# A change to a kernel

A Trainium2 kernel in raw Bass. Each change is traced through the code before it is run; then its result is given, and at the end why.

## The inputs

From the reference program:

~~~python
kernel_name = 'mk_prb_d1_jaxref_r8_cb12b9'
~~~

The reference program's inputs, by name, type and shape:

~~~text
L0_attn_x: float32 [2, 1024, 128]
L0_attn_wq: float32 [128, 1024]
L0_attn_wk_down: float32 [128, 64]
L0_attn_wv_down: float32 [128, 64]
L0_attn_wk_up: float32 [32, 128]
L0_attn_wv_up: float32 [32, 128]
L0_attn_wo: float32 [1024, 128]
L0_ffn_Wqkv: float32 [6, 128, 3072]
L0_ffn_q_scale: float32 [6, 64]
L0_ffn_k_scale: float32 [6, 64]
L0_ffn_Wo: float32 [6, 1024, 128]
L0_ffn_ln_g: float32 [6, 128]
L0_ffn_ln_b: float32 [6, 128]
L0_ffn_W1: float32 [6, 128, 682]
L0_ffn_b1: float32 [6, 682]
L0_ffn_W2: float32 [6, 341, 128]
L0_ffn_b2: float32 [6, 128]
~~~

## The kernel

This version passes the check below. Parts that the changes do not touch are left out, as marked.

~~~python
from contextlib import ExitStack
import numpy as np
import concourse.bass as bass
from concourse import mybir
F32 = mybir.dt.float32
F32R = mybir.dt.float32r
BF16 = mybir.dt.bfloat16
ALU = mybir.AluOpType
ACT = mybir.ActivationFunctionType
AXX = mybir.AxisListType.X
AXXY = mybir.AxisListType.XY
P = 128
B, T, D = 2, 1024, 128
NT = T // P
TILES = B * NT
GH, KV, GD, LAT = 8, 2, 128, 32
REP = GH // KV
G_SCALE = float(GD) ** -0.5
DEPTH, LH, LD, WIN = 6, 16, 64, 32
HALF = LD // 2
HD = LH * LD
NP = LH // 2
NW = P // WIN
QK_SCALE = 8.0
FF = int(D * 4 * 2 / 3)
FJ = [(0, 128), (128, 128), (256, FF - 256)]
CH = 512
NC = B * T // CH
NEG = -1.0e30
C_SH, C_ID, C_LAST, C_CAUS, C_1, C_MASK = 0, 1, 128, 160, 288, 289
C_N = C_MASK + 2 * 64
# ... lines 32 to 37 stand in the diff
STEPS = DEPTH * TILES + 11
NSTEP = B * KV * (NT // 2) * REP
# ... lines 40 to 46 stand in the diff
    c[:, C_ID:C_ID + P] = np.eye(P)
    c[:, C_1] = 1.0
# ... lines 49 to 51 left out
    first = inside & ((i[:, None] >= WIN) | (k >= WIN))
# ... lines 53 to 61 left out
    scale = np.power(base[None, :], power[:, None])
    cos, sin = np.cos(freqs), np.sin(freqs)
    eight = f(QK_SCALE)
    tabs = [cos / scale, cos / scale, -sin / scale, sin / scale,
            eight * cos * scale, eight * cos * scale, -sin * scale * eight, sin * scale * eight]
    tabs = np.concatenate(tabs, axis=1).astype(f).reshape(NT, P, 4 * LD).transpose(1, 0, 2)
    return c, np.ascontiguousarray(tabs)
def build(nc, x, wqT, wkd4, wvd, wkuT, wvuT, wo, wqk, wvo, w1, w2, par, sca, cst_d, tab_d, out):
    ctx = ExitStack()
    with ctx:
        def sb(name, shape, dtype=F32):
            return ctx.enter_context(nc.sbuf_tensor(name, shape, dtype))
        def sem(name):
            return ctx.enter_context(nc.semaphore(name))
        cst = sb("cst", [P, C_N])
# ... lines 77 to 83 stand in the diff
        qkraw = sb("qkraw", [P, 2, HD])
        w1w = sb("w1w", [P, B * T], F32R)
        W1H, W1L = w1w[:, 0:2 * FF], w1w[:, 2 * FF:4 * FF]
        W1 = sb("W1", [P, 2 * FF])
        W2 = sb("W2", [P, 2, 3, D])
# ... lines 89 to 99 stand in the diff
        ident = cst[:, C_ID:C_ID + P]
        caus = cst[:, C_CAUS:C_CAUS + P]
# ... lines 102 to 105 left out
        small = sb("small", [P, 512])
# ... lines 107 to 109 left out
        rs = small[:, 64:64 + 7 * 33].rearrange("p (k n) -> p k n", k=7)
        rin = small[:, 370:436].rearrange("p (i n) -> p i n", i=2)
        nmax = small[:, 328:344]
        den = small[:, 344:360]
        st6 = small[:, 360:366]
# ... lines 115 to 133 stand in the diff
        gptL = [arena[:, o:o + REP * NT * P].rearrange("p (h k t) -> p h k t", h=REP, k=NT) for o in (0, 13056)]
        gptS = [arena[:, o:o + REP * NT // 2 * P].rearrange("p (h k t) -> p h k t", h=REP, k=NT // 2) for o in (6144, 11008)]
        X = arena[:, 4096:6144].rearrange("p (b t) -> p b t", b=B)
# ... lines 137 to 151 left out
        def bk(i):
            return banks[:, 512 * i:512 * i + 512]
        def two(i):
            return banks[:, 512 * i:512 * i + 1024]
        def halves(i):
            return two(i).rearrange("p (o k t) -> p k o t", o=2, k=NP)
        s = {}
        for n in ("gw_mm ln_xT wvo_mm gL_mm gS_mm gA_mm gB_mm gC_mm gK_mm gQ_mm gV_mm gX_mm gy_mm go_mm "
                  "gw_cp x_init wvo_cp gK_up gQ_up graw va_cp gL_exp gS_exp gA_cp grc_cp "
                  "st_bn st_ag st_eps ln_x0 rs_0 ln_mr gK_lo gQ_lo gL_max gS_max gB_cp gC_cp grec gy_n g_add "
# ... lines 162 to 177 stand in the diff
        def after(eng, name, n):
            if n > 0:
                eng.wait_ge(s[name], n)
# ... lines 181 to 183 left out
        def is_tile(G):
            return 0 <= G <= LAST_TILE
        def chunk_at(G, lag):
            c = (G - lag) // 4
            return c if (G - lag) % 4 == 0 and 0 <= c < DEPTH * NC else None
# ... lines 189 to 191 left out
        def columns(c):
            b, t0 = divmod(c % NC * CH, T)
# ... lines 194 to 217 left out
        for it in range(B * KV - 1):
# ... lines 219 to 233 left out
        def _(sp):
# ... lines 235 to 270 left out
            def place_queries(it, z):
# ... lines 272 to 277 left out
                for h in range(REP):
                    for o, part in ((0, stH), (1, stL), (2, stH), (3, stL)):
                        sp.dma_start(gQ[h][LAT * o:LAT * (o + 1), CH * z:CH * (z + 1)].bitcast(F32), part[LAT * h:LAT * (h + 1), :].bitcast(F32))\
                          .then_inc(gQ_in[h], 16)
# ... lines 282 to 288 stand in the diff
            load_w2(1)
            load_par(0)
            load_par(1)
            sp.wait_ge(s["wk_L"], 1)
            sp.wait_ge(s["wq_L"], 1)
            sp.dma_start(WVO0, wvo[0]).then_inc(wvo_in, 16)
# ... lines 295 to 301 stand in the diff
                    sp.wait_ge(s["wk_L"], l + 1)
                    sp.wait_ge(s["wq_L"], l + 1)
# ... lines 304 to 312 left out
                if n == 3 and l + 1 < DEPTH:
                    sp.wait_ge(s["tab"], 8 * l + 8)
                    load_scales(l + 1)
                if n == 10 and 0 < l and l + 1 < DEPTH:
                    sp.wait_ge(s["f_mm"], NC * l)
                    load_w2(l + 1)
# ... lines 319 to 325 stand in the diff
            sp.wait_ge(out_in, 16 * NC)
        @block.gpsimd
        def _(pool):
            pool.memset(xs[:, :, 0:1], 0.0).then_inc(s["zeroed"], 1)
            pool.memset(zrow[:, :], 0.0).then_inc(s["zeroed"], 1)
            def rounded(w, wH, name):
# ... lines 332 to 340 stand in the diff
                pool.tensor_tensor(xsL[:, b, t0:t0 + CH], xs[:, b, t0:t0 + CH], xsH[:, b, t0:t0 + CH], ALU.subtract)\
                    .then_inc(s["xs_L"], 1)
# ... lines 343 to 349 left out
            def shifted(c):
                b, t0 = divmod(c * CH, T)
                pool.wait_ge(s["x_init"], c + 1)
                x = columns(c)
                pool.tensor_copy(xs[0:64, b, t0:t0 + CH], x[0:64, :]).then_inc(s["xs"], 1)
                pool.wait_ge(s["zeroed"], 2)
                pool.wait_ge(s["xs"], 2 * c + 1)
                pool.tensor_copy(xs[64:128, b, t0 + 1:t0 + 1 + CH], x[64:128, :]).then_inc(s["xs"], 1)
                pool.wait_ge(s["xs"], 2 * c + 2)
            def upper_first(c):
                b, t0 = divmod(c * CH, T)
                pool.wait_ge(s["xs"], 2 * c + 2)
                rounded(xs[:, b, t0:t0 + CH], xsH[:, b, t0:t0 + CH], "xs_H")
            def lower_weights(l, z, nameH, nameL):
                pool.wait_ge(s[nameH], l + 1)
                pool.tensor_tensor(qkL[:, z, :], qkraw[:, z, :], qkH[:, z, :], ALU.subtract).then_inc(s[nameL], 1)
# ... lines 366 to 368 left out
            for z, (upper, lower) in enumerate((("wk_H", "wk_L"), ("wq_H", "wq_L"))):
                rounded(qkraw[:, z, :], qkH[:, z, :], upper)
                lower_weights(0, z, upper, lower)
# ... lines 372 to 378 stand in the diff
                pool.wait_ge(s["gK_lo"], 2 * it + z + 1)
            def split_queries(it, z):
# ... lines 381 to 385 left out
                pool.tensor_tensor(stL, raw[1], stH, ALU.subtract).then_inc(s["gQ_lo"], 1)
# ... lines 387 to 393 left out
            for c in range(2):
# ... lines 395 to 401 stand in the diff
            def over(a, k):
                return a.rearrange("p (h o) -> p h o", o=1).to_broadcast([P, LH, k])
# ... lines 404 to 415 left out
            def scale_probs(k):
                if is_tile(k):
# ... lines 418 to 420 left out
                    pool.tensor_tensor(p, p, d, ALU.mult).then_inc(s["p_nrm"], 1)
            def rotate_keys(k):
                if is_tile(k):
                    pool.wait_ge(s["k_s"], k + 1)
                    pool.tensor_tensor(kc, kc, ks, ALU.add).then_inc(s["k_add"], 1)
            def rotate_queries(k):
# ... lines 427 to 446 stand in the diff
                        pool.wait_ge(s["k_ss"], k + 1)
                        pool.wait_ge(s["q_ss"], k + 1)
                    after(pool, "ln_eps", k - 3)
                    after(pool, "rk", k)
                    pool.tensor_scalar(rs[:, 0, :], rin[:, k % 2, :], 1e-24, None, ALU.max).then_inc(s["r_cl"], 1)
                    pool.wait_ge(s["r_cl"], k + 1)
                    pool.tensor_scalar(rs[:, 1, :].bitcast(mybir.dt.int32), rs[:, 0, :].bitcast(mybir.dt.int32), -0.5,
                                       float(0x5F3759DF), ALU.mult, ALU.add).then_inc(s["r_y0"], 1)
# ... lines 455 to 464 left out
                    pool.tensor_tensor(rs[:, 4, :], rs[:, 1, :], rs[:, 6, :], ALU.mult).then_inc(s["rk"], 1)
# ... lines 466 to 469 left out
                    pool.tensor_tensor(heads(kc), heads(kc), over(rs[:, 4, 0:LH], LD), ALU.mult).then_inc(s["k_nrm"], 1)
# ... lines 471 to 474 left out
                    pool.tensor_tensor(heads(qc), heads(qc), over(rs[:, 4, LH:2 * LH], LD), ALU.mult).then_inc(s["q_nrm"], 1)
# ... lines 476 to 486 left out
            def shifted_lower(c):
                if c is not None and c < (DEPTH - 1) * NC:
                    lower_shifted(c + NC)
# ... lines 490 to 499 stand in the diff
                next_key_weights(G)
# ... lines 501 to 506 left out
        def _(act):
# ... lines 508 to 510 left out
            def columns_in(g4, bank):
                b, t0 = divmod(4 * g4, NT)
                act.activation(X[:, b, P * t0:P * (t0 + 4)], bk(bank), ACT.Copy).then_inc(s["x_init"], 1)
# ... lines 514 to 516 left out
            def unit_out(unit):
                kind, n, z = unit
                bank = bank_of(unit)
# ... lines 520 to 526 stand in the diff
                if kind == "Q":
                    act.wait_ge(s["gQ_mm"], 2 * n + z + 1)
                    if n == 0:
                        for h in range(REP * z):
                            act.wait_ge(gQ_in[h], 64)
                        act.activation(stH, bk(bank), ACT.Copy).then_inc(s["gQ_up"], 1)
# ... lines 533 to 545 left out
            def shifted(c, x):
                b, t0 = divmod((c % NC) * CH, T)
# ... lines 548 to 614 left out
            def square_queries(k):
                if is_tile(k):
                    act.wait_ge(s["q_mm"], k + 1)
                    after(act, "q_ss", k)
                    act.activation(sqq, two(0), ACT.Square).then_inc(s["q_sq"], 1)
            def next_query_upper(k):
                if is_tile(k) and k % TILES == TILES - 1 and k < LAST_TILE:
                    act.wait_ge(s["q_mm"], k + 1)
                    upper_weights(k // TILES + 1, 1, "wq_H")
# ... lines 624 to 632 stand in the diff
                    after(act, "s_mm", k)
                    act.activation(qT.rearrange("p k (o t) -> p k o t", o=2), halves(2), ACT.Copy).then_inc(s["qT_cp"], 1)
            def copy_probs(k):
                if is_tile(k):
                    act.wait_ge(s["pt_mm"], k + 1)
                    after(act, "o_mm", k)
# ... lines 639 to 646 stand in the diff
            def copy_values_upper(k):
                if is_tile(k):
                    copy_values(k, 1)
            def mask_scores(k):
                if is_tile(k):
                    mask = masks[0 if tile_at(k)[1] == 0 else 1].rearrange("p (e k) -> p e k", e=1).to_broadcast([P, LH, 64])
                    act.wait_ge(s["v_cp0"], k + 1)
                    act.wait_ge(s["v_cp1"], k + 1)
# ... lines 655 to 661 stand in the diff
                    folded_upper(k // TILES + 1, 0)
            def next_folded_upper(k):
                if is_tile(k) and k % TILES == TILES - 1 and k < LAST_TILE:
                    folded_upper(k // TILES + 1, 1)
            def exponentials(k):
                if is_tile(k):
                    act.wait_ge(s["s_sub"], k + 1)
                    act.activation(prob[:, k % 2, :], prob[:, k % 2, :], ACT.Exp).then_inc(s["s_exp"], 1)
            def copy_layer(c):
                if c is not None and c < (DEPTH - 1) * NC:
                    act.wait_ge(s["xT_mm"], c + 1)
                    shifted(c + NC, bk(XT_BANK))
            def copy_columns(k):
# ... lines 675 to 684 stand in the diff
                    after(act, "rk", k)
                    act.activation(rs[:, 5, :], rs[:, 3, :], ACT.Ln).then_inc(s["y_ln"], 1)
                    act.wait_ge(s["y_ln"], k + 1)
                    act.activation(rs[:, 6, :], rs[:, 5, :], ACT.Exp, scale=-0.5).then_inc(s["y_exp"], 1)
                    if k == LAST_TILE + 4:
                        act.preload_act_table_set("gelu_and_others")
            def gelu(c, j):
                if c is not None:
                    m = FJ[j][1]
# ... lines 694 to 702 stand in the diff
                act.wait_ge(par_in[l % 2], 16 * (l // 2) + 16)
                for j in range(3):
                    after(act, f"a_mm{j}", NC * l)
                act.activation(W1H[:, :], W1[:, :], ACT.Copy, scale=parv[:, l % 2, V_G:V_G + 1]).then_inc(s["w1_H"], 1)
# ... lines 707 to 713 left out
            act.wait_ge(s["ones"], 2)
            for G in range(STEPS):
                next_key_upper(G)
# ... lines 717 to 723 stand in the diff
                copy_keys(G - 1)
# ... lines 725 to 729 left out
                next_folded_lower(G - 1)
                mask_scores(G - 1)
# ... lines 732 to 740 stand in the diff
                x, h, y, q = (w[:, k, 0:n] for k in range(4))
                dve.tensor_scalar(h, x, -0.5, None, ALU.mult).then_inc(s[name], 1)
                dve.tensor_scalar(y.bitcast(mybir.dt.int32), x.bitcast(mybir.dt.int32), -0.5, float(0x5F3759DF),
                                  ALU.mult, ALU.add).then_inc(s[name], 1)
                for k in range(3):
                    dve.wait_ge(s[name], count + 3 * k + 2)
                    dve.tensor_tensor(q, y, y, ALU.mult).then_inc(s[name], 1)
# ... lines 748 to 752 left out
            def moments_of(b):
# ... lines 754 to 761 left out
                dve.tensor_scalar(rs[:, 0, NT * b:NT * (b + 1)], gag[:, NT * b:NT * (b + 1), 1], 1e-5, None, ALU.add).then_inc(s["st_eps"], 1)
                dve.wait_ge(s["st_eps"], b + 1)
# ... lines 764 to 770 stand in the diff
                dve.wait_ge(s["gQ_up"], 2 * it + z + 1)
                dve.tensor_tensor(stL, bk(bank), stH, ALU.subtract).then_inc(s["gQ_lo"], 1)
# ... lines 773 to 827 left out
                    peak_short(t + 1)
# ... lines 829 to 837 stand in the diff
                return a.rearrange("p (h z k) -> p h z k", h=LH, z=2)[:, :, ::-1, :]
# ... lines 839 to 887 left out
            def maxima(k):
                if is_tile(k):
                    dve.wait_ge(s["s_mm"], k + 1)
                    dve.reduce_max(nmax[:, :], two(4).rearrange("p (h k) -> p h k", h=LH), AXX).then_inc(s["s_max"], 1)
            def subtract(k):
                if is_tile(k):
                    after(dve, "pt_mm", k - 1)
                    dve.wait_ge(s["s_max"], k + 1)
                    dve.tensor_tensor(prob[:, k % 2, :].rearrange("p (z h c) -> p z h c", z=2, h=LH),
# ... lines 897 to 911 stand in the diff
                    dve.wait_ge(s["ln_ag"], k + 1)
                    dve.wait_ge(s["r_cl"], k + 3)
                    dve.tensor_scalar(rin[:, k % 2, 32:33], ag[:, k % 2, 1:2], 1e-5, None, ALU.add).then_inc(s["ln_eps"], 1)
            def w1_lower(l):
                dve.wait_ge(s["w1_H"], l + 1)
                dve.scalar_tensor_tensor(W1L[:, :], W1[:, :], parv[:, l % 2, V_G:V_G + 1], W1H[:, :], ALU.mult,
                                         ALU.subtract).then_inc(s["w1_L"], 1)
            def gated(c, j):
                if c is not None:
                    m = FJ[j][1]
# ... lines 922 to 928 stand in the diff
                    biases(c // NC + 1)
# ... lines 930 to 940 left out
            cosine_keys(0)
# ... lines 942 to 962 stand in the diff
                next_w1_lower(ahead_at(G, 13))
# ... lines 964 to 969 left out
        def _(pe):
            def mm(o, l, r, start=True, stop=True):
                return pe.matmul(o, l, r, start=start, stop=stop)
            pe.wait_ge(lat_wq, 32)
            for kv in range(KV):
                for h in range(REP):
                    ins = mm(bk(6)[:, P * kv + LAT * h:P * kv + LAT * (h + 1)], gwqT[:, kv * REP + h, :], gwku)
            ins.then_inc(s["gw_mm"], 1)
            pe.wait_ge(c_in, 16)
            def input_columns(g4, bank):
                for k in range(4):
                    ins = pe.transpose(bk(bank)[:, P * k:P * k + P], Xt[:, 4 * g4 + k, :], ident)
# ... lines 982 to 985 left out
            def unit_in(unit):
# ... lines 987 to 999 left out
                if kind == "V":
                    pe.wait_ge(lat_w, 48)
                    pe.wait_ge(s["x_init"], 2 * n + 2)
                    for t in range(NT):
                        ins = mm(o[:, 2 * LAT * t:2 * LAT * (t + 1)], X[:, n, P * t:P * (t + 1)], gwv)
# ... lines 1005 to 1010 left out
            freed = {}
# ... lines 1012 to 1014 left out
            def products(l, r):
# ... lines 1016 to 1018 left out
                for q in range(4):
                    for o in range(2):
# ... lines 1021 to 1027 stand in the diff
                for j in range(3):
                    after(pe, f"gl{j}", NC * l)
                    after(pe, f"h{j}", NC * l)
                claim(7)
                for k in range(6):
                    j0, m = FJ[k % 3]
                    at = j0 + FF * (k // 3)
                    ins = mm(bk(7)[0:m, k:k + 1], W1[:, at:at + m], parv[:, l % 2, V_B:V_B + 1])
                ins.then_inc(s["b1_mm"], 1)
                freed[7] = ("b1", l + 1)
            def projected(k, z):
                b, i = tile_at(k)
                xH, xL = xsH[:, b, P * i:P * (i + 1)], xsL[:, b, P * i:P * (i + 1)]
                claim(0, 1)
                for h in range(2):
# ... lines 1043 to 1045 left out
                    ins = mm(bk(h), xL, qkH[:, z, c0:c1], False, True)
                return ins
            def project_keys(k):
                if is_tile(k):
                    pe.wait_ge(s["xs_L"], k // 4 + 1)
                    pe.wait_ge(s["wk_L"], k // TILES + 1)
                    projected(k, 0).then_inc(s["k_mm"], 1)
                    freed[0] = freed[1] = ("k_s", k + 1)
            def score_row(o, it, h, i):
                n = (i + 1) * P
# ... lines 1056 to 1062 stand in the diff
                if t == 0:
                    pe.wait_ge(s["x_init"], 2)
                if t == 0:
                    pe.wait_ge(s["gmask"], 2)
                if p == 0 and h == 0:
                    pe.wait_ge(s["gK_lo"], 2 * it + 2)
# ... lines 1069 to 1076 left out
            def turn(unit, src, nb):
                o = bk(bank_of(unit))
                pe.wait_ge(s[vacated(unit)[0]], vacated(unit)[1])
                for k in range(nb):
                    ins = pe.transpose(o[:, P * k:P * (k + 1)], src[:, P * k:P * (k + 1)], ident)
# ... lines 1082 to 1166 left out
            def transposes(src):
                claim(2, 3)
                for k in range(NP):
                    for o in range(2):
                        r = slice(64 * o, 64 * o + 64)
                        ins = pe.transpose(bk(2 + o)[:, 64 * k:64 * (k + 1)], src[r, P * k:P * (k + 1)], ident[r, r])
# ... lines 1173 to 1183 left out
            def transpose_queries(k):
                if is_tile(k):
                    pe.wait_ge(s["q_nrm"], k + 1)
                    transposes(qc).then_inc(s["qT_mm"], 1)
                    freed[2] = freed[3] = ("qT_cp", k + 1)
            def transpose_probs(k):
                if is_tile(k):
# ... lines 1191 to 1220 stand in the diff
                if is_tile(k):
                    values(k, 0)
            def values_upper(k):
                if is_tile(k):
                    values(k, 1)
# ... lines 1226 to 1233 stand in the diff
                        for m in range(NQ):
                            for w in range(NW):
                                ins = pe.matmul(bk(PV_BANK)[WIN * w:WIN * (w + 1), 0:D], ptile[:, NQ * z + m, WIN * w:WIN * (w + 1)],
                                                block_of(k, w - 1 + z)[:, D * m:D * (m + 1)],
                                                start=(z, m) == (0, 0), stop=(z, m) == (1, NQ - 1), skip_group_check=True)
                    ins.then_inc(s["o_mm"], 1)
# ... lines 1240 to 1246 left out
            def ln_columns(k):
                if is_tile(k):
# ... lines 1249 to 1272 stand in the diff
                    for j in range(3):
                        pe.wait_ge(s[f"h{j}"], c + 1)
                    claim(DN_BANK)
                    for t in range(4):
                        for j in range(3):
                            m = FJ[j][1] + (j == 2)
                            ins = mm(bk(DN_BANK)[:, P * t:P * (t + 1)], gl[j][0:m, P * t:P * (t + 1)], W2[0:m, c // NC % 2, j, :], j == 0, j == 2)
# ... lines 1280 to 1284 left out
            def layer_columns(c):
                if c is not None and c < (DEPTH - 1) * NC:
                    pe.wait_ge(s["x_new"], c + 1)
                    claim(XT_BANK)
                    for k in range(4):
                        ins = pe.transpose(bk(XT_BANK)[:, P * k:P * (k + 1)], Xt[:, c % NC * 4 + k, :], ident)
                    ins.then_inc(s["xT_mm"], 1)
                    freed[XT_BANK] = ("xs", 2 * (c + NC) + 2)
            for G in range(STEPS):
# ... lines 1294 to 1304 left out
                up_value(chunk_at(G, 12), 1)
                next_products_lower(G - 2)
# ... lines 1307 to 1317 stand in the diff
_OUT = ("out_0_dram", (B, T, D))
def kernel(L0_attn_x, L0_attn_wq, L0_attn_wk_down, L0_attn_wv_down, L0_attn_wk_up, L0_attn_wv_up, L0_attn_wo,
# ... lines 1320 to 1338 left out
    cst, tabs = shape_constants()
    ins = {
        "x": a(L0_attn_x),
        "wqT": a(L0_attn_wq).T,
        "wkd4": np.broadcast_to(a(L0_attn_wk_down).reshape(D, KV, 1, LAT), (D, KV, 4, LAT)).reshape(D, KV, 4 * LAT),
        "wvd": a(L0_attn_wv_down),
        "wkuT": a(L0_attn_wk_up).T,
# ... lines 1346 to 1366 left out
~~~

## The check

Each version is built for the chip and then run in the instruction-level simulator with its race detector on. The run must end, and the outputs must be finite and agree with the reference within bounds. A version can fail by a data race, a semaphore race, a deadlock, NaN or inf, wrong values, a read of memory that it has not written, or a refusal by the build. The simulator fills memory that was never written with NaN and refuses most reads of bytes that still belong to an earlier tile.

## Change 1, to the kernel above

~~~diff
--- before.py
+++ after.py
@@ -32,6 +32,7 @@
 (V_G, V_B, V_B1A, V_B1G) = 0, 1, 2, 5
 V_N = 8
 RV = 6
+KB = 6
 NQ = 4
 STEPS_OF_LAYER = TILES
 LAST_TILE = DEPTH * TILES - 1
@@ -40,7 +41,8 @@
 PAIRS = B * KV * (NT // 2)
 PAIRS_OF_BATCH = KV * (NT // 2)
 PV_BANK, V_BANK, XT_BANK, DN_BANK = 6, 4, 7, 7
-LAST_GELUS = (1, 2,)
+GATE_BANK, VALUE_BANK = (6, 7, 7), (6, 7, 6)
+LAST_GELU = 2
 def shape_constants():
     c = np.zeros((P, C_N), np.float32)
     i = np.arange(P)
@@ -77,7 +79,6 @@
         parv = sb("parv", [P, 2, V_N])
         b1p = sb("b1p", [P, 6])
         sca_s = sb("sca_s", [P, 4 * LD])
-        tabc = sb("tabc", [P, NT, 4 * LD])
         tabs = sb("tabs", [P, NT, 4 * LD])
         qkH = sb("qkH", [P, 2, HD], F32R)
         qkL = sb("qkL", [P, 2, HD], F32R)
@@ -89,11 +90,14 @@
         xsH = sb("xsH", [P, B, T + 1], F32R)
         xsL = sb("xsL", [P, B, T + 1], F32R)
         xs = sb("xs", [P, B, T + 1])
-        xnw = sb("xnw", [P, 4 * CH], F32R)
-        xnH, xnL = (xnw[:, 2 * CH * i:2 * CH * (i + 1)].rearrange("p (f n) -> p f n", f=2) for i in range(2))
-        M = sb("M", [P, NQ, NQ, D])
+        xnw = sb("xnw", [P, 3 * CH], F32R)
+        quarters = [xnw[:, CH * i:CH * (i + 1)] for i in range(3)] + [w1w[:, 4 * FF:4 * FF + CH]]
+        xnH, xnL = quarters[0:2], quarters[2:4]
+        MH = sb("MH", [P, NQ, NQ, D], F32R)
         gq2 = sb("gq2", [P, 2, T], F32R)
-        gK = [xnw[:, T * z:T * (z + 1)] for z in range(2)]
+        ML = gq2.rearrange("p z t -> p (z t)").rearrange("p (q m n) -> p q m n", q=NQ, m=NQ)
+        vst = sb("vst", [P, 2, 2 * CH])
+        gK = [quarters[0:2], quarters[2:4]]
         gQ = [xsH[:, 1, 0:T], xsL[:, 1, 0:T], gq2[:, 0, :], gq2[:, 1, :]]
         stH, stL = (w1w[:, CH * z:CH * (z + 1)] for z in range(2))
         identR, causR = (w1w[:, 2 * CH + P * z:2 * CH + P * (z + 1)] for z in range(2))
@@ -115,19 +119,19 @@
         ag = small[:, 366:370].rearrange("p (i n) -> p i n", i=2)
         g6 = small[:, 370:466].rearrange("p (t k) -> p t k", k=6)
         gag = small[:, 466:498].rearrange("p (t k) -> p t k", k=2)
+        nmr = small[:, 498:500]
         lns = sb("lns", [P, 2, D])
         lnx = sb("lnx", [P, D])
         zrow = sb("zrow", [1, D // 2])
-        xnf = sb("xnf", [P, D])
-        arena = sb("arena", [P, 19200])
-        kT = arena[:, 0:1280].rearrange("p (k t) -> p k t", k=NP)
-        qT = arena[:, 1280:2304].rearrange("p (k t) -> p k t", k=NP)
-        kc, ks, qc, qs = (arena[:, 2304 + HD * i:2304 + HD * (i + 1)] for i in range(4))
-        sqk, sqq = (arena[:, 6400 + HD * i:6400 + HD * (i + 1)] for i in range(2))
-        ptile = arena[:, 8448:9472].rearrange("p (k t) -> p k t", k=NP)
-        gl = [arena[:, 9472 + CH * j:9472 + CH * (j + 1)] for j in range(3)]
-        vw = arena[:, 11008:11008 + RV * HD].rearrange("p (s n) -> p s n", s=RV)
-        WVO = arena[:, 17152:19200].rearrange("p (z k n) -> p z k n", z=2, k=NP)
+        arena = sb("arena", [P, 19456])
+        kT = arena[:, 0:NP * KB * WIN].rearrange("p (k t) -> p k t", k=NP)
+        qT = arena[:, 1536:2560].rearrange("p (k t) -> p k t", k=NP)
+        kc, ks, qc, qs = (arena[:, 2560 + HD * i:2560 + HD * (i + 1)] for i in range(4))
+        sqk, sqq = (arena[:, 6656 + HD * i:6656 + HD * (i + 1)] for i in range(2))
+        ptile = arena[:, 8704:9728].rearrange("p (k t) -> p k t", k=NP)
+        gl = [arena[:, 9728 + CH * j:9728 + CH * (j + 1)] for j in range(3)]
+        vw = arena[:, 11264:11264 + RV * HD].rearrange("p (s n) -> p s n", s=RV)
+        WVO = arena[:, 17408:19456].rearrange("p (z k n) -> p z k n", z=2, k=NP)
         def block_of(k, b):
             n = NW * k + b
             return vw[:, n // 2 % RV, 512 * (n % 2):512 * (n % 2 + 1)]
@@ -162,16 +166,17 @@
                   "zeroed gmask ln_x1").split():
             s[n] = sem(n)
         for n in ("k_mm q_mm kT_mm qT_mm s_mm pt_mm o_mm lnB_mm g_mm0 g_mm1 g_mm2 a_mm0 a_mm1 a_mm2 f_mm M_mm b1_mm v_mm0 v_mm1 xT_mm "
-                  "k_sq q_sq kT_cp qT_cp s_exp pt_cp xn_cp xn_H y_sq y_ln y_exp gl0 gl1 gl2 xs xs_H wk_H wq_H w1_H M_H v_cp0 v_cp1 s_msk "
+                  "k_sq q_sq kT_cp qT_cp s_exp pt_cp xn_H y_sq y_ln y_exp gl0 gl1 gl2 xs xs_H wk_H wq_H w1_H M_H M_L v_cp0 v_cp1 s_msk "
                   "s_sum s_inv k_c k_s k_ss q_c q_s q_ss r_cl r_y0 r_q r_r s_max s_sub ln_x ln_bn ln_ag ln_eps "
                   "x1 h0 h1 h2 x_new b1 fin_add ones "
-                  "p_nrm k_add q_add look rk k_nrm q_nrm xn_L tab xs_L wk_L wq_L w1_L pads vw_0").split():
+                  "p_nrm k_add q_add look rk k_nrm q_nrm row_mr xn_L tab xs_L wk_L wq_L w1_L pads vw_0").split():
             s[n] = sem(n)
         c_in, qk_in, wvo_in, w1_in, sca_in, tab_in = (
             sem(n) for n in ("c_in", "qk_in", "wvo_in", "w1_in", "sca_in", "tab_in"))
         w2_in = [sem("w2_in0"), sem("w2_in1")]
         par_in = [sem("par_in0"), sem("par_in1")]
         rows_in = [sem("rows_in0"), sem("rows_in1")]
+        v_in = [sem("v_in0"), sem("v_in1")]
         lat_w, lat_wq, lat_k, out_in = (sem(n) for n in ("lat_w", "lat_wq", "lat_k", "out_in"))
         gQ_in = [sem(f"gQ_in{h}") for h in range(REP)]
         xl_in = [sem(f"xl_in{i}") for i in range(4)]
@@ -282,7 +287,7 @@
             place_queries(0, 0)
             load_qk(0)
             load_scales(0)
-            sp.dma_start(tabc[:, :, :], tab_d).then_inc(tab_in, 16)
+            sp.dma_start(tabs[:, 0:NT // 2, :], tab_d[:, 0:NT // 2, :]).then_inc(tab_in, 16)
             place_queries(0, 1)
             load_w1(0)
             load_w2(0)
@@ -295,7 +300,27 @@
             for it in range(1, B * KV):
                 for z in range(2):
                     place_queries(it, z)
+            sp.wait_ge(s["gK_lo"], 2 * B * KV)
+            sp.wait_ge(s["gQ_lo"], 2 * B * KV)
+            sp.dma_start(tabs[:, NT // 2:NT, :], tab_d[:, NT // 2:NT, :]).then_inc(tab_in, 16)
+            def load_table(k):
+                l, n = divmod(k, TILES)
+                if 0 <= k <= LAST_TILE and n >= NT and l + 1 < DEPTH:
+                    sp.wait_ge(s["q_s"], k + 1)
+                    sp.wait_ge(s["tab"], NT * (l + 1) + n - NT)
+                    sp.dma_start(tabs[:, n - NT, :], tab_d[:, n - NT, :]).then_inc(tab_in, 16)
+            def place_values(k, g):
+                if k <= LAST_TILE:
+                    sp.wait_ge(s[f"v_cp{g}"], k + 1)
+                    after(sp, "o_mm", k - 1)
+                    for q in range(2 * g, 2 * g + 2):
+                        for w in range(NW):
+                            sp.dma_start(block_of(k, w)[WIN * q:WIN * (q + 1), :], vst[WIN * w:WIN * (w + 1), g, CH * (q % 2):CH * (q % 2 + 1)])\
+                              .then_inc(v_in[g], 16)
             out_t = out.rearrange("b (t p) d -> p (b t) d", p=P)
+            for k in range(2):
+                for g in range(2):
+                    place_values(k, g)
             for k in range(LAST_TILE + 1):
                 l, n = divmod(k, TILES)
                 if n == 2 and l + 1 < DEPTH:
@@ -319,7 +344,10 @@
                 if n == 12 and l > 0 and l + 1 < DEPTH:
                     sp.wait_ge(s["x_new"], NC * l)
                     load_par(l + 1)
+                place_values(k + 2, 0)
                 rows_in_place(k)
+                place_values(k + 2, 1)
+                load_table(k + 3)
             for c in range(NC):
                 sp.wait_ge(s["fin_add"], c + 1)
                 sp.dma_start(out_t[:, 4 * c:4 * c + 4, :], res[:, 4 * c:4 * c + 4, :]).then_inc(out_in, 16)
@@ -332,9 +360,9 @@
                 one = cst[:, C_1:C_1 + 1].to_broadcast([P, w.shape[-1]])
                 pool.tensor_tensor(wH, w, one, ALU.mult).then_inc(s[name], 1)
             def scale_table(l, n, count):
-                pool.wait_ge(tab_in, 16)
+                pool.wait_ge(tab_in, 16 * (1 + n // (NT // 2)) if l == 0 else 32 + 16 * (NT * (l - 1) + n + 1))
                 pool.wait_ge(sca_in, 16 * l + 16)
-                pool.tensor_tensor(tabs[:, n, :], tabc[:, n, :], sca_s[:, :], ALU.mult).then_inc(s["tab"], 1)
+                pool.tensor_tensor(tabs[:, n, :], tabs[:, n, :], sca_s[:, :], ALU.mult).then_inc(s["tab"], 1)
             def lower_shifted(c):
                 b, t0 = divmod((c % NC) * CH, T)
                 pool.wait_ge(s["xs_H"], c + 1)
@@ -372,7 +400,7 @@
             pool.wait_ge(s["wq_L"], 1)
             def split_keys(it, z):
                 pool.wait_ge(s["graw"], 4 * it + z - 3)
-                k = gK[it % 2][:, CH * z:CH * (z + 1)]
+                k = gK[it % 2][z]
                 rounded(raw[0], k, "gK_up")
                 pool.wait_ge(s["gK_up"], 2 * it + z + 1)
                 pool.tensor_tensor(k[64:128, :], raw[0][64:128, :], k[64:128, :], ALU.subtract).then_inc(s["gK_lo"], 1)
@@ -395,7 +423,7 @@
                 upper_first(c)
                 lower_shifted(c)
             pool.wait_ge(s["k_mm"], 1)
-            pool.memset(kT[:, :, 0:WIN], 0.0).then_inc(s["look"], 1)
+            pool.memset(kT[:, :, (KB - 1) * WIN:KB * WIN], 0.0).then_inc(s["look"], 1)
             pool.wait_ge(s["ones"], 2)
             def heads(a):
                 return a.rearrange("p (h k) -> p h k", h=LH)
@@ -427,20 +455,16 @@
                 if is_tile(k):
                     pool.wait_ge(s["q_s"], k + 1)
                     pool.tensor_tensor(qc, qc, qs, ALU.add).then_inc(s["q_add"], 1)
-            def lower_columns(k):
-                if is_tile(k):
-                    at, f = k % 4 * P, k // 4 % 2
-                    pool.wait_ge(s["xn_H"], k + 1)
-                    pool.tensor_tensor(xnL[:, f, at:at + P], xnf[:, :], xnH[:, f, at:at + P], ALU.subtract)\
-                        .then_inc(s["xn_L"], 1)
-            def lookback(k):
-                if is_tile(k) and k > 0:
+            def clear_lookback(k):
+                if is_tile(k) and k > 0 and k % NT == 0:
+                    at = (NW * k - 1) % KB * WIN
                     pool.wait_ge(s["s_mm"], k)
-                    if k % NT == 0:
-                        pool.memset(kT[:, :, 0:WIN], 0.0).then_inc(s["look"], 1)
-                    else:
-                        pool.wait_ge(s["kT_cp"], k)
-                        pool.tensor_copy(kT[:, :, 0:WIN], kT[:, :, P:P + WIN]).then_inc(s["look"], 1)
+                    pool.memset(kT[:, :, at:at + WIN], 0.0).then_inc(s["look"], 1)
+            def row_shifts(k):
+                if is_tile(k):
+                    pool.wait_ge(s["rk"], k + 5)
+                    pool.tensor_scalar(nmr[:, k % 2:k % 2 + 1], ag[:, k % 2, 0:1], rs[:, 4, 32:33], -1.0, ALU.mult, ALU.mult)\
+                        .then_inc(s["row_mr"], 1)
             def seeds(k):
                 if is_tile(k) or is_tile(k - 4):
                     if is_tile(k):
@@ -490,10 +514,10 @@
             for G in range(STEPS):
                 first_steps(G)
                 clear_values(G)
-                lower_columns(G - 6)
                 refine(G - 1)
+                row_shifts(G - 5)
                 scale_keys(G - 1)
-                lookback(G - 1)
+                clear_lookback(G - 1)
                 rotate_queries(G - 1)
                 next_query_weights(G - 1)
                 shifted_lower(chunk_at(G, 14))
@@ -520,7 +544,7 @@
                 if kind == "K":
                     act.wait_ge(s["gK_mm"], 2 * n + z + 1)
                     if n == 0:
-                        act.activation(gK[0][:, CH * z:CH * (z + 1)], bk(bank), ACT.Copy).then_inc(s["gK_up"], 1)
+                        act.activation(gK[0][z], bk(bank), ACT.Copy).then_inc(s["gK_up"], 1)
                     else:
                         after(act, "gK_lo", 2 * n + z)
                         act.activation(raw[0], bk(bank), ACT.Copy).then_inc(s["graw"], 1)
@@ -624,9 +648,11 @@
             def copy_keys(k):
                 if is_tile(k):
                     act.wait_ge(s["kT_mm"], k + 1)
-                    act.wait_ge(s["look"], k + 1)
-                    act.activation(kT[:, :, WIN:WIN + P].rearrange("p k (o t) -> p k o t", o=2), halves(2), ACT.Copy)\
-                       .then_inc(s["kT_cp"], 1)
+                    after(act, "s_mm", k)
+                    first = NW * k % KB // 2
+                    at = kT.rearrange("p k (o t) -> p k o t", t=2 * WIN)
+                    at = at[:, :, 2::-2, :] if first == 2 else at[:, :, first:first + 2, :]
+                    act.activation(at, halves(2), ACT.Copy).then_inc(s["kT_cp"], 1)
             def copy_queries_T(k):
                 if is_tile(k):
                     act.wait_ge(s["qT_mm"], k + 1)
@@ -639,8 +665,9 @@
                     act.activation(ptile.rearrange("p k (o t) -> p k o t", o=2), halves(2), ACT.Copy).then_inc(s["pt_cp"], 1)
             def copy_values(k, g):
                 act.wait_ge(s[f"v_mm{g}"], k + 1)
-                after(act, "o_mm", k - 2 + g)
-                act.activation(vw[:, (2 * k + g) % RV, :], two(V_BANK), ACT.Copy).then_inc(s[f"v_cp{g}"], 1)
+                if k:
+                    act.wait_ge(v_in[g], P * k)
+                act.activation(vst[:, g, :], two(V_BANK), ACT.Copy).then_inc(s[f"v_cp{g}"], 1)
             def copy_values_lower(k):
                 if is_tile(k):
                     copy_values(k, 0)
@@ -655,7 +682,7 @@
                     act.activation(two(4).rearrange("p (h k) -> p h k", h=LH), mask, ACT.Copy).then_inc(s["s_msk"], 1)
             def folded_upper(l, r):
                 act.wait_ge(s["M_mm"], 2 * l + r + 1)
-                act.activation(M.rearrange("p q (o r) n -> p o q r n", r=2)[:, :, :, r, :],
+                act.activation(MH.rearrange("p q (o r) n -> p o q r n", r=2)[:, :, :, r, :],
                                two(2).rearrange("p (o q n) -> p o q n", o=2, q=NQ), ACT.Copy).then_inc(s["M_H"], 1)
             def next_folded_lower(k):
                 if is_tile(k) and k % TILES == TILES - 1 and k < LAST_TILE:
@@ -675,10 +702,14 @@
                 if is_tile(k):
                     at, f = k % 4 * P, k // 4 % 2
                     act.wait_ge(s["lnB_mm"], k + 1)
-                    after(act, "xn_L", k)
                     after(act, "f_mm", k // 4 - 1)
-                    act.activation(xnf[:, :], bk(6)[:, 0:P], ACT.Copy).then_inc(s["xn_cp"], 1)
-                    act.activation(xnH[:, f, at:at + P], bk(6)[:, 0:P], ACT.Copy).then_inc(s["xn_H"], 1)
+                    act.activation(xnH[f][:, at:at + P], bk(6)[:, 0:P], ACT.Copy).then_inc(s["xn_H"], 1)
+            def normalise_rows(k):
+                if is_tile(k):
+                    act.wait_ge(s["row_mr"], k + 1)
+                    after(act, "lnB_mm", k)
+                    act.activation(lnx[:, :], lns[:, k % 2, :], ACT.Identity, bias=nmr[:, k % 2:k % 2 + 1], scale=rs[:, 4, 32:33])\
+                       .then_inc(s["ln_x"], 1)
             def roots(k):
                 if is_tile(k) or is_tile(k - 4):
                     act.wait_ge(s["r_r"], k + 1)
@@ -694,9 +725,9 @@
                     after(act, "f_mm", c)
                     act.wait_ge(s["b1"], c // NC + 1)
                     act.wait_ge(s[f"g_mm{j}"], c + 1)
-                    act.activation(gl[j][0:m, :], bk(6 + j % 2)[0:m, :], ACT.Gelu, bias=b1p[0:m, 3 + j:4 + j])\
+                    act.activation(gl[j][0:m, :], bk(GATE_BANK[j])[0:m, :], ACT.Gelu, bias=b1p[0:m, 3 + j:4 + j])\
                        .then_inc(s[f"gl{j}"], 1)
-                    if j in LAST_GELUS and c < DEPTH * NC - 1:
+                    if j == LAST_GELU and c < DEPTH * NC - 1:
                         act.preload_act_table_set("natural_log_exp_and_others")
             def upper_w1(l):
                 act.wait_ge(w1_in, 16 * l + 16)
@@ -717,7 +748,7 @@
                 gelu(chunk_at(G, 10), 0)
                 if G:
                     square_keys(G)
-                gelu(chunk_at(G, 10), 1)
+                gelu(chunk_at(G, 10), 2)
                 copy_layer(chunk_at(G, 13))
                 shifted_upper(chunk_at(G, 13))
                 exponentials(G - 2)
@@ -732,9 +763,10 @@
                 roots(G)
                 next_query_upper(G)
                 next_w1_upper(ahead_at(G, 12))
+                gelu(chunk_at(G, 9), 1)
                 copy_probs(G - 2)
+                normalise_rows(G - 4)
                 next_folded_upper(G - 1)
-                gelu(chunk_at(G, 10), 2)
         @block.vector
         def _(dve):
             def rsqrt(w, n, name, count):
@@ -764,7 +796,7 @@
             def key_lower(it, z):
                 bank = bank_of(("K", it, z))
                 dve.wait_ge(s["gK_up"], 2 * it + z + 1)
-                k = gK[it % 2][64:128, CH * z:CH * (z + 1)]
+                k = gK[it % 2][z][64:128, :]
                 dve.tensor_tensor(k, bk(bank)[64:128, :], k, ALU.subtract).then_inc(s["gK_lo"], 1)
             def query_lower(it, z):
                 bank = bank_of(("Q", it, z))
@@ -829,9 +861,7 @@
             reciprocals(PAIRS - 1)
             scale_outputs(PAIRS - 2)
             add_outputs(PAIRS - 2)
-            dve.memset(gl[2][64:128, :], 1.0).then_inc(s["ones"], 1)
             dve.memset(rin[:, :, :], 1.0).then_inc(s["ones"], 1)
-            dve.wait_ge(s["ones"], 2)
             def heads(a):
                 return a.rearrange("p (h k) -> p h k", h=LH)
             def swapped(a):
@@ -897,15 +927,26 @@
                                       two(4).rearrange("p (h z c) -> p z h c", z=2, h=LH),
                                       nmax[:, :].rearrange("p (z h c) -> p z h c", z=1, c=1).to_broadcast([P, 2, LH, WIN]),
                                       ALU.subtract).then_inc(s["s_sub"], 1)
-            def normalise_rows(k):
-                if is_tile(k):
-                    dve.wait_ge(s["rk"], k + 5)
-                    after(dve, "lnB_mm", k)
-                    dve.scalar_tensor_tensor(lnx[:, :], lns[:, k % 2, :], ag[:, k % 2, 0:1],
-                                             rs[:, 4, 32:33].to_broadcast([P, D]), ALU.subtract, ALU.mult).then_inc(s["ln_x"], 1)
+            def lower_columns(k):
+                if is_tile(k):
+                    at, f = k % 4 * P, k // 4 % 2
+                    dve.wait_ge(s["xn_H"], k + 1)
+                    dve.tensor_tensor(xnL[f][:, at:at + P], bk(6)[:, 0:P], xnH[f][:, at:at + P], ALU.subtract).then_inc(s["xn_L"], 1)
+            def folded_lower(l, r):
+                dve.wait_ge(s["M_H"], 2 * l + r + 1)
+                m = [a.rearrange("p q (o r) n -> p o q r n", r=2)[:, :, :, r, :] for a in (MH, ML)]
+                dve.tensor_tensor(m[1], two(2).rearrange("p (o q n) -> p o q n", o=2, q=NQ), m[0], ALU.subtract).then_inc(s["M_L"], 1)
+            def next_folded_lower(k):
+                if is_tile(k) and k % TILES == TILES - 1 and k < LAST_TILE:
+                    folded_lower(k // TILES + 1, 0)
+            def next_folded_upper(k):
+                if is_tile(k) and k % TILES == TILES - 1 and k < LAST_TILE:
+                    folded_lower(k // TILES + 1, 1)
             def moments(k):
                 if is_tile(k):
                     dve.wait_ge(rows_in[k % 2], 48 * (k // 2) + 48)
+                    after(dve, "row_mr", k - 1)
+                    after(dve, "ln_x", k - 1)
                     dve.bn_stats(st6[:, :], lns[:, k % 2, :]).then_inc(s["ln_bn"], 1)
                     dve.wait_ge(s["ln_bn"], k + 1)
                     dve.bn_aggr(ag[:, k % 2, :], st6[:, :]).then_inc(s["ln_ag"], 1)
@@ -922,7 +963,7 @@
                     dve.wait_ge(s[f"a_mm{j}"], c + 1)
                     dve.wait_ge(s[f"gl{j}"], c + 1)
                     dve.wait_ge(s["b1"], c // NC + 1)
-                    dve.scalar_tensor_tensor(gl[j][0:m, :], bk(6 + j % 2)[0:m, :], b1p[0:m, j:j + 1], gl[j][0:m, :],
+                    dve.scalar_tensor_tensor(gl[j][0:m, :], bk(VALUE_BANK[j])[0:m, :], b1p[0:m, j:j + 1], gl[j][0:m, :],
                                              ALU.add, ALU.mult).then_inc(s[f"h{j}"], 1)
             def next_biases(c):
                 if c is not None and c % NC == NC - 1 and c < DEPTH * NC - 1:
@@ -942,21 +983,26 @@
             dve.wait_ge(s["xs"], 2 * NC)
             sine_keys(0)
             scale_outputs(PAIRS - 1)
+            dve.memset(gl[2][64:128, :], 1.0).then_inc(s["ones"], 1)
+            folded_lower(0, 0)
             add_outputs(PAIRS - 1)
+            folded_lower(0, 1)
             for G in range(STEPS):
                 if G == 1:
                     biases(0)
                 moments(G - 5)
                 sum_queries(G - 1)
                 cosine_queries(G - 1)
+                lower_columns(G - 6)
                 gated(chunk_at(G, 12), 1)
                 gated(chunk_at(G, 11), 0)
                 sine_queries(G - 1)
                 residual(chunk_at(G, 13))
                 gated(chunk_at(G, 12), 2)
-                normalise_rows(G - 5)
+                next_folded_lower(G - 2)
                 maxima(G - 2)
                 subtract(G - 2)
+                next_folded_upper(G - 2)
                 if G:
                     cosine_keys(G)
                 next_biases(chunk_at(G, 12))
@@ -1021,7 +1067,7 @@
                         h = slice(64 * o, 64 * o + 64)
                         ins = mm(bk(2 + o)[:, P * q:P * (q + 1)], w[h, 0, 4 * r + q, :], w[h, 1, 4 * r + q, :])
                 ins.then_inc(s["M_mm"], 1)
-                freed[2] = freed[3] = ("M_H", 2 * l + r + 1)
+                freed[2] = freed[3] = ("M_L", 2 * l + r + 1)
             def shifts(l):
                 pe.wait_ge(w1_in, 16 * l + 16)
                 pe.wait_ge(par_in[l % 2], 16 * (l // 2) + 16)
@@ -1056,7 +1102,7 @@
                 q = query_tile(h, i)
                 for k in range(0, n, CH):
                     w = min(CH, n - k)
-                    mm(o[:, k:k + w], q, gK[it % 2][:, k:k + w], True, k + w < n)
+                    mm(o[:, k:k + w], q, gK[it % 2][k // CH][:, 0:w], True, k + w < n)
                 return mm(o[:, n - P:n], identR, causR, False, True)
             def score_long(t):
                 it, p, h = long_at(t)
@@ -1191,30 +1237,37 @@
                     pe.wait_ge(s["p_nrm"], k + 1)
                     transposes(prob[:, k % 2, :]).then_inc(s["pt_mm"], 1)
                     freed[2] = freed[3] = ("pt_cp", k + 1)
+            def key_pair(r, j, n):
+                n = n % KB
+                if n + 1 < KB:
+                    return kT[r, j, WIN * n:WIN * (n + 2)]
+                return kT[r, j, :].rearrange("p (b t) -> p b t", b=KB)[:, KB - 1::1 - KB, :]
             def scores(k):
                 if is_tile(k):
                     pe.wait_ge(s["kT_cp"], k + 1)
                     pe.wait_ge(s["qT_cp"], k + 1)
                     pe.wait_ge(s["s_msk"], k + 1)
+                    pe.wait_ge(s["look"], k // NT + 1)
                     for j in range(NP):
                         for w in range(NW):
                             for o in range(2):
                                 r = slice(64 * o, 64 * o + 64)
                                 ins = pe.matmul(bk(4 + o)[WIN * w:WIN * (w + 1), 64 * j:64 * (j + 1)],
-                                                qT[r, j, WIN * w:WIN * (w + 1)], kT[r, j, WIN * w:WIN * w + 64],
+                                                qT[r, j, WIN * w:WIN * (w + 1)], key_pair(r, j, NW * k + w - 1),
                                                 start=False, stop=True, skip_group_check=True)
                     ins.then_inc(s["s_mm"], 1)
                     freed[4] = freed[5] = ("s_sub", k + 1)
             def values(k, g):
                 b, i = tile_at(k)
-                pe.wait_ge(s["xs"], 2 * (k // 4) + 2)
-                pe.wait_ge(s["M_H"], 2 * (k // TILES) + 2)
+                pe.wait_ge(s["xs_L"], k // 4 + 1)
+                pe.wait_ge(s["M_L"], 2 * (k // TILES) + 2)
                 claim(V_BANK, V_BANK + 1)
+                xH, xL = xsH[:, b, P * i:P * (i + 1)], xsL[:, b, P * i:P * (i + 1)]
                 for z in range(2):
-                    t0 = P * i + 64 * g + WIN * z
-                    for q in range(NQ):
-                        ins = pe.matmul(bk(V_BANK + z)[WIN * q:WIN * (q + 1), :], xs[:, b, t0:t0 + WIN],
-                                        M[:, q, :, :].rearrange("p m n -> p (m n)"), start=True, stop=True, skip_group_check=True)
+                    mH, mL = (a[:, 2 * g + z, :, :].rearrange("p m n -> p (m n)") for a in (MH, ML))
+                    mm(bk(V_BANK + z), xH, mH, True, False)
+                    mm(bk(V_BANK + z), xH, mL, False, False)
+                    ins = mm(bk(V_BANK + z), xL, mH, False, True)
                 ins.then_inc(s[f"v_mm{g}"], 1)
                 freed[V_BANK] = freed[V_BANK + 1] = (f"v_cp{g}", k + 1)
             def values_lower(k):
@@ -1226,8 +1279,8 @@
             def weigh(k):
                 if is_tile(k):
                     pe.wait_ge(s["pt_cp"], k + 1)
-                    pe.wait_ge(s["v_cp0"], k + 1)
-                    pe.wait_ge(s["v_cp1"], k + 1)
+                    for g in range(2):
+                        pe.wait_ge(v_in[g], P * (k + 1))
                     pe.wait_ge(s["vw_0"], 1)
                     claim(PV_BANK)
                     for z in range(2):
@@ -1249,24 +1302,24 @@
                     pe.wait_ge(s["ln_x"], k + 1)
                     claim(6)
                     pe.transpose(bk(6)[:, 0:P], lnx[:, :], ident).then_inc(s["lnB_mm"], 1)
-                    freed[6] = ("xn_H", k + 1)
+                    freed[6] = ("xn_L", k + 1)
             def up(c, j, at, name):
                 m = FJ[j][1]
-                f, i = c % 2, 6 + j % 2
+                f, i = c % 2, (VALUE_BANK if at < FF else GATE_BANK)[j]
                 pe.wait_ge(s["w1_L"], c // NC + 1)
                 pe.wait_ge(s["xn_L"], 4 * c + 4)
                 claim(i)
-                mm(bk(i)[0:m, :], W1H[:, at:at + m], xnH[:, f, :], True, False)
-                mm(bk(i)[0:m, :], W1L[:, at:at + m], xnH[:, f, :], False, False)
-                mm(bk(i)[0:m, :], W1H[:, at:at + m], xnL[:, f, :], False, True).then_inc(s[name], 1)
+                mm(bk(i)[0:m, :], W1H[:, at:at + m], xnH[f], True, False)
+                mm(bk(i)[0:m, :], W1L[:, at:at + m], xnH[f], False, False)
+                mm(bk(i)[0:m, :], W1H[:, at:at + m], xnL[f], False, True).then_inc(s[name], 1)
             def up_gate(c, j):
                 if c is not None:
                     up(c, j, FF + FJ[j][0], f"g_mm{j}")
-                    freed[6 + j % 2] = (f"gl{j}", c + 1)
+                    freed[GATE_BANK[j]] = (f"gl{j}", c + 1)
             def up_value(c, j):
                 if c is not None:
                     up(c, j, FJ[j][0], f"a_mm{j}")
-                    freed[6 + j % 2] = (f"h{j}", c + 1)
+                    freed[VALUE_BANK[j]] = (f"h{j}", c + 1)
             def down(c):
                 if c is not None:
                     pe.wait_ge(w2_in[c // NC % 2], 16 * (c // NC // 2) + 16)
@@ -1307,11 +1360,11 @@
                 down(chunk_at(G, 13))
                 transpose_probs(G - 3)
                 up_value(chunk_at(G, 12), 2)
-                up_gate(chunk_at(G, 11), 2)
                 scores(G - 2)
                 next_products_upper(G - 2)
                 if G:
                     project_keys(G)
+                up_gate(chunk_at(G, 10), 2)
                 next_shifts(chunk_at(G, 12))
                 layer_columns(chunk_at(G, 13))
                 transpose_keys(G - 1)
~~~

### Trace

1. Hunks in order.
- Constants: `KB = 6`, gate and value bank tables, `LAST_GELU = 2`.
- Buffers: `tabc` dropped; `xnw` cut to 3*CH with a fourth quarter in `w1w`; `M` becomes `MH` plus `ML` over `gq2`; `vst` new; `nmr` = small[498:500]; `xnf` dropped; arena 19456, most views moved by 256.
- Semaphores: `M_L`, `row_mr`, `v_in[2]` added, `xn_cp` dropped.
- SP: the table arrives in two halves, then per slot; `place_values` DMAs `vst` to `vw`.
- Pool: `scale_table` in place, `clear_lookback`, `row_shifts`; `lower_columns` and `lookback` leave.
- ACT: `copy_keys` ring, `vst` copies, `normalise_rows`, gelu order.
- DVE: `lower_columns`, `folded_lower`, memset of `gl[2]` moved.
- PE: `key_pair`, values as three f32r products, new banks and claims.

2. Layout. `kT` takes 8*6*32 = 1536 columns, and `qT` starts at 1536. The queries end at 6656, squares at 8704, `ptile` at 9728, `gl` at 11264, `vw` at 11264+6144 = 17408, `WVO` at 19456. All abut. FF = 341, so 4*FF+CH = 1876, inside `w1w`'s 2048 columns; W1L ends at 1364. `ML` needs 4*4*128 = 2048, exactly `gq2`. New `vst` (2048 columns) replaces `tabc` (2048), so space does not grow by much.

3. Key ring. Tile k writes blocks 4k..4k+3 mod 6. `first` is 0, 2, 1 for k = 0, 1, 2. For first = 2, `2::-2` selects pairs 2, 0, that is blocks 4,5,0,1: correct. Tile 1 reads block 3 as its lookback, which tile 0 left in place. `key_pair` at n = 5 gives blocks 5 then 0 through `KB - 1::1 - KB`. The negative step is in the free dimension, as in the existing `swapped`; partitions still come from dim 0. Can tile k overwrite a block still being read? `after(act, "s_mm", k)` means scores(k-1) has finished.

4. Batch start. At k = 8 the lookback is block 31%6 = 1, and the memset address is (32-1)%6 = 1. Tile 8 writes blocks 2..5. Scores wait `look` ≥ k//NT+1 = 2, and `copy_keys(9)`, which reuses block 1, waits s_mm 9. Tile 0 uses block 5, zeroed by the initial memset. Tile 88 gives count 12 against 88//8+1 = 12.

5. Values. `v_mm` g holds q = 2g+z, 128 tokens on partitions. `block_of(k, w)[WIN*q:...]` takes `vst[WIN*w:..., g, CH*(q%2):...]`, the old meaning. Each g gets 2*4 DMAs, 128 increments per tile; weigh waits P*(k+1). The Trainium skill's DMA page states that two DMAs in flight on one semaphore can fill each other's count. Here only the complete sum is awaited, and the next eight are issued only after `v_cp` k+2, whose copy waits `v_in` P*(k+1). That closes the mixing. Reuse: `vw` keeps three tiles; `after(sp, "o_mm", k - 1)` finishes weigh(k-2), the last reader of tile k-3. Tile 0's lookback is in slot 5, overwritten by tile 2 only after o_mm 1.

6. SP order. In its turn k, SP waits on v_cp of tile k+2, then rows of k, then q_s of tile k+3. Those come about steps k+3 and k+4, while weigh(k+3) and moments(k+1) come later. No cycle appears in printed lines.

7. Table loads. `load_table(8)` waits tab 8; `load_table(9)` waits tab 9, so each later DMA is ordered behind the previous scale. `scale_table(1,0)` waits 32+16 = 48. q_s orders the earlier q_c read on the same engine; `rotate_queries` relies on that too, waiting q_s alone before reading `qc`. The first two DMAs are less clear: n < 4 waits `tab_in` 16, while the second half may add increments. It is issued after `gK_lo` and `gQ_lo` 8. Whether the pool's first 16-wait precedes its last split is in lines left out, so the race is possible but not shown.

8. Layer norm on ACT. `normalise_rows(G-4)` in ACT step G needs `row_mr` from pool step G+1, after refine(G). Does that deadlock? refine(G) needs `y_exp` from `roots(G)`, which stands earlier in ACT step G; roots itself already needs DVE step G+1's sums through `q_ss`. No backward dependence is printed. The moment buffer: `after(dve, "row_mr", k - 1)` covers ag[k%2], last read for k-2; normalise reads ag no longer. Identity with `[P,1]` bias and scale is legal, and nmr = -mean*rstd gives the right sum. The wait protecting rs[:,4] from the next refine is left out.

9. Folded weights. `products` frees banks 2 and 3 on `M_L`, so ACT and DVE have both read. At G = 17, DVE `next_folded_lower(15)` follows `lower_columns(11)`, and ACT's `next_folded_upper(15)` ends step 16 behind products_upper. If `copy_columns(11)` were in ACT step 17 this would cycle; in step 16 it does not. The call is among lines 725 to 729 left out. `normalise_rows(11)` closing step 15 suits step 16.

10. Prologue. The `gl[2]` memset now follows `sine_keys(0)` and `scale_outputs(PAIRS - 1)`, as `gl[2]` (10752..11264) overlaps gptS[1] from 11008. Pool and ACT wait `ones` 2 later. The place of table scaling and of project_keys(0) against products(0,1) is left out; no cycle is provable.

11. Gates. Gate 1 at lag 9 runs late in the step, waits f_mm c, then gelu 0 and gelu 2 at lag 10; the table is restored after gelu 2, before `exponentials`. Gate 2 in bank 7 claims after gl1; value 2 in bank 6 is released by h2. `lower_columns` reads bank 6 after xn_H, and the bank is freed on `xn_L`: no collision. ln_columns, both ups and gated use the same tables.

12. f32r values. xsH, xsL, MH, ML give three products per full bank, start on the first, stop on the last. The next layer's overwrite of xsH follows `xT_mm`, which PE issues after those products; the Trainium skill's TensorE page states that matmuls complete in program order. Precision is as in the projections.

13. Forecast. No printed line shows a fault. The riskiest new access is the DMA into `vw`, closed by `after(sp, "o_mm", k - 1)` and `v_in` P*(k+1). A prologue or layer-change deadlock, and the shared `tab_in`, remain possible in unseen lines. The likeliest result is a pass.

Verdict before the run: it passes the check (chance of passing: 66 in 100).

### Result

The version passed the check.

## Why change 1 passed

A near version failed with a data race:

~~~text
RaceCondition: Single-core race (core 0)
READ(arena) without proper synchronization with prior op WRITE(arena) which is DVE instruction #308, but this READ is only synchronized with DVE instructions through #307.
Prior Instruction I-11571 : DVE Memset out=[dt.float32@arena_set+1255936:[[19456, 64], [1, 512]]] mode=Const constant=1065353216  update:S[ones]++1
Current Instruction I-18428 :  PE Matmult wait:S[gC_cp]>=64 out=[dt.float32@banks_set+3712:[[4096, 32], [1, 128]]] in=[dt.float32@arena_set+11008:[[19456, 128], [1, 128]], dt.float32@arena_set+17696:[[19456, 128], [1, 32]]] start_tensor_calc=True stop_tensor_calc=False tile_size=(128, 32) tile_position=(0, 0) 
~~~

From that version to this one:

~~~diff
--- before.py
+++ after.py
@@ -456,4 +456,9 @@
                     pool.wait_ge(s["q_s"], k + 1)
                     pool.tensor_tensor(qc, qc, qs, ALU.add).then_inc(s["q_add"], 1)
+            def clear_lookback(k):
+                if is_tile(k) and k > 0 and k % NT == 0:
+                    at = (NW * k - 1) % KB * WIN
+                    pool.wait_ge(s["s_mm"], k)
+                    pool.memset(kT[:, :, at:at + WIN], 0.0).then_inc(s["look"], 1)
             def row_shifts(k):
                 if is_tile(k):
@@ -513,4 +518,5 @@
                 row_shifts(G - 5)
                 scale_keys(G - 1)
+                clear_lookback(G - 1)
                 rotate_queries(G - 1)
                 next_query_weights(G - 1)
@@ -856,7 +862,5 @@
             scale_outputs(PAIRS - 2)
             add_outputs(PAIRS - 2)
-            dve.memset(gl[2][64:128, :], 1.0).then_inc(s["ones"], 1)
             dve.memset(rin[:, :, :], 1.0).then_inc(s["ones"], 1)
-            dve.wait_ge(s["ones"], 2)
             def heads(a):
                 return a.rearrange("p (h k) -> p h k", h=LH)
@@ -980,4 +984,5 @@
             sine_keys(0)
             scale_outputs(PAIRS - 1)
+            dve.memset(gl[2][64:128, :], 1.0).then_inc(s["ones"], 1)
             folded_lower(0, 0)
             add_outputs(PAIRS - 1)
@@ -1243,5 +1248,5 @@
                     pe.wait_ge(s["qT_cp"], k + 1)
                     pe.wait_ge(s["s_msk"], k + 1)
-                    pe.wait_ge(s["look"], 1)
+                    pe.wait_ge(s["look"], k // NT + 1)
                     for j in range(NP):
                         for w in range(NW):
~~~

The easiest place to break is the arena shift. `gl` moved by 256 columns, from 9472 to 9728, so `gl[2]` is now columns 10752..11264. `gptS[1]` starts at 11008. In the earlier passing kernel `gl[2]` was 10496..11008 and only touched that start, so layout alone kept the early memset clear of `gptS[1]`.

The near version kept `dve.memset(gl[2][64:128, :], 1.0)` right behind `add_outputs(PAIRS - 2)`. The message names the pair. Its write offset 1255936 is 64*19456 + 10752, which is partitions 64 to 127 of `gl[2]`. The read at `arena_set+11008` is a PE matmul over 128 columns, waiting `gC_cp` >= 64, the last of the `NSTEP` = 64 steps. It is ordered with DVE through #307 and the memset is #308. The diff also adds `clear_lookback` and the `look` count in `scores`; the message does not concern them, and this run does not show whether they were needed.

This version issues the memset after `scale_outputs(PAIRS - 1)`. That call handles the last pair, so it likely waits for PE's last weighted product; its body is left out. `act.wait_ge(s["ones"], 2)` still holds ACT's loop, including its writes to `gl`, behind the memset.

The rule that two accesses to the same bytes on different engines, one of them a write, need an ordering semaphore comes from the message, and the Trainium skill's overview says the same of unsynced engines. The pass settles nothing about the chip: not run.

The trace in hindsight. The forecast was right. Step 10 decided it: it gave the overlap 10752..11264 against 11008 and the memset's new place, but not the line that orders it. Step 13 then named "the DMA into `vw`" as riskiest; the near run shows this overlap did break.

Step 11 is false in "ln_columns, both ups and gated use the same tables": `ln_columns` uses no table but the literal `claim(6)` and `bk(6)`; the rest holds, as `up` uses both tables and `gated` uses `VALUE_BANK`.

Steps 7, 9 and 10 rested on left-out lines: the pool's first `tab_in` wait, the place of `copy_columns(11)`, and the prologue order. The pass settles these for the simulator: no semaphore race on `tab_in` and no deadlock was reported.

To carry over. When views of one shared buffer are moved, recompute which old and new views now overlap, and check that each early initialising write comes after the last read of the view it newly covers.
